# A change to a kernel

A Trainium2 kernel in raw Bass. Each change is traced through the code before it is run; then its result is given, and at the end why.

## The inputs

From the reference program:

~~~python
kernel_name = 'mk_hybrid_d2_jaxref_r8_af8f7c'
~~~

The reference program's inputs, by name, type and shape:

~~~text
L0_attn_a_x: float32 [4, 1024, 128]
L0_attn_a_W_in: float32 [512, 128]
L0_attn_a_conv_w: float32 [256, 4]
L0_attn_a_conv_b: float32 [256]
L0_attn_a_W_xproj: float32 [33, 256]
L0_attn_a_A_log: float32 [16]
L0_attn_a_D_param: float32 [256]
L0_attn_a_W_out: float32 [128, 256]
L0_attn_b_qkv_weight: float32 [384, 128]
L0_attn_b_proj_weight: float32 [128, 128]
L0_attn_b_proj_bias: float32 [128]
L0_ffn_router_W: float32 [128, 15]
L0_ffn_router_b: float32 [15]
L0_ffn_sW1: float32 [128, 128]
L0_ffn_sb1: float32 [128]
L0_ffn_sW2: float32 [128, 128]
L0_ffn_sb2: float32 [128]
L0_ffn_eW1: float32 [15, 128, 128]
L0_ffn_eb1: float32 [15, 128]
L0_ffn_eW2: float32 [15, 128, 128]
L0_ffn_eb2: float32 [15, 128]
L1_attn_a_Wq: float32 [128, 128]
L1_attn_a_Wk: float32 [128, 128]
L1_attn_a_Wv: float32 [128, 128]
L1_attn_a_Wbeta: float32 [64, 128]
L1_attn_a_bbeta: float32 [64]
L1_attn_a_Wmix: float32 [64, 128]
L1_attn_a_bmix: float32 [64]
L1_attn_a_Wout: float32 [128, 128]
L1_attn_a_bout: float32 [128]
L1_attn_a_ln_g: float32 [128]
L1_attn_a_ln_b: float32 [128]
L1_attn_b_W_qkv: float32 [384, 128]
L1_attn_b_b_qkv: float32 [384]
L1_attn_b_W_o: float32 [128, 128]
L1_attn_b_b_o: float32 [128]
L1_ffn_router_W: float32 [128, 15]
L1_ffn_router_b: float32 [15]
L1_ffn_sW1: float32 [128, 128]
L1_ffn_sb1: float32 [128]
L1_ffn_sW2: float32 [128, 128]
L1_ffn_sb2: float32 [128]
L1_ffn_eW1: float32 [15, 128, 128]
L1_ffn_eb1: float32 [15, 128]
L1_ffn_eW2: float32 [15, 128, 128]
L1_ffn_eb2: float32 [15, 128]
~~~

## The kernel

This version passes the check below. Parts that the changes do not touch are left out, as marked.

~~~python
from contextlib import ExitStack
import numpy as np
import concourse.bass as bass
from concourse import mybir
P = 128
BATCH, SEQ = 4, 1024
TILES = BATCH * SEQ // P
TPB = SEQ // P
GT = 4
BLK = GT * P
BLOCKS = TILES // GT
LN_EPS = 1e-5
# ... lines 13 to 20 left out
    def __init__(self, eng, sem, base=0):
        self.eng, self.sem, self.base, self.n = eng, sem, base, 0
# ... lines 23 to 26 left out
class Banks:
    def __init__(self, psum):
        self.psum, self.taken = psum, 0
    def take(self, *dims):
        n = int(np.prod(dims)) // BLK
        banks = self.psum[:, self.taken:self.taken + n, :].rearrange("p n k -> p (n k)")
        self.taken += n
        letters = " ".join("abcd"[:len(dims)])
        return banks.rearrange(f"p ({letters}) -> p {letters}", **dict(zip("abcd", dims)))
# ... lines 36 to 80 left out
def select_parts():
    sel = np.zeros((P, 2, 2, P), np.float32)
    for c in range(P):
        head, d = c % 32 // 8, c % 8
        for i, parts in enumerate(((0, 1, 0), (0, 0, 1))):
            for k, part in enumerate(parts):
# ... lines 87 to 113 stand in the diff
        ins.then_inc(self.stat_link, 1)
    def aggregate(self, dve, q, negate=False):
        dve.wait_ge(self.stat_link, 2 * q + 1)
# ... lines 117 to 120 left out
        dve.wait_ge(self.stat_link, 2 * q + 2)
        if negate:
            self.nc.vector.tensor_scalar(self.mv[:, :, 0], self.mv[:, :, 0], -1.0, None, ALU.mult)
        self.nc.vector.tensor_scalar_add(self.mv[:, :, 1], self.mv[:, :, 1], LN_EPS).then_inc(self.stats_ready, 1)
    def invert(self, pool, q):
        pool.wait_ge(self.stats_ready, q + 1)
# ... lines 127 to 133 stand in the diff
            dve.wait_ge(xn_used, q)
        for j in range(GT):
            ins = self.nc.vector.tensor_scalar(self.xn[:, j, :], self.x[:, tile(j), :], self.mv[:, j, 0:1],
                                               self.rstd[:, j:j + 1], ALU.subtract, ALU.mult)
        ins.then_inc(self.xn_ready, 1)
    def transpose(self, pe, q):
        pe.wait_ge(self.xn_ready, q + 1)
        pe.wait_ge(self.xt_ready, q)
        for j in range(GT):
            ins = pe.transpose(self.xt_ps[:, j, :], self.xn[:, j, :], self.const["ident"][:, :])
        ins.then_inc(self.xt_ps_ready, 1)
    def copy(self, act, q, p, xt_used=None):
        act.wait_ge(self.xt_ps_ready, q + 1)
        if xt_used is not None:
            act.wait_ge(*xt_used)
        self.nc.scalar.copy(self.xt[:, p, :], self.xt_ps[:, :, :]).then_inc(self.xt_ready, 1)
NS = 16
SW = 32
DI = 2 * P
HALVES = 2
CONV = 4
CHUNK = 32
CHUNKS = P // CHUNK
# ... lines 157 to 162 left out
def mamba_stage(nc, x, const, w, loads, name):
    with ExitStack() as ctx:
        def sb(n, shape, dt=F32):
            return ctx.enter_context(nc.sbuf_tensor(f"{name}_{n}", shape, dt))
        def sem(n):
            return nc.alloc_semaphore(f"{name}_{n}")
# ... lines 169 to 176 left out
def mamba_scan(nc, x, const, w, loads, name, y, gate, xc, flag, coef_dram):
    with ExitStack() as ctx:
        def sb(n, shape, dt=F32):
            return ctx.enter_context(nc.sbuf_tensor(f"{name}_{n}", shape, dt))
        def sem(n):
            return nc.alloc_semaphore(f"{name}_{n}")
        banks = Banks(const["psum"])
        tr_ps = banks.take(GT, P)
        ring_ps = banks.take(2, BATCH, P)
        small_ps = banks.take(BLK)
        g_ps = tr_ps
# ... lines 188 to 194 stand in the diff
        tc = sb("tc", [P, HALVES, BATCH, P])
# ... lines 196 to 223 left out
        tc_done, xc2_ready, xc_ready, kept = sem("tc_done"), sem("xc2_ready"), sem("xc_ready"), sem("kept")
# ... lines 225 to 228 left out
        h_ready, hm_ready, y_ready, y_copied = sem("h_ready"), sem("hm_ready"), sem("y_ready"), sem("y_copied")
# ... lines 230 to 233 left out
        block = ctx.enter_context(nc.Block())
# ... lines 235 to 242 left out
        def _(sp):
            for copies, loaded in (x_first, x_rest, later):
                for dst, src in copies:
                    sp.dma_start(dst, src).then_inc(loaded, 16)
            for tt in range(TPB):
                sp.wait_ge(out_coef_ready, tt + 1)
                sp.dma_start(coef_dram[slice(tt * P, (tt + 1) * P), :], out_coef[:, :, :, :]).then_inc(coef_stored, 16)
            sp.wait_ge(coef_stored, 16 * TPB)
# ... lines 251 to 277 left out
            def tokens(a, tr_free):
                pe.wait_ge(norm.xn_ready, a + 1)
                pe.wait_ge(gt_ready, tr_free)
                for j in range(BATCH):
                    ins = pe.transpose(tr_ps[:, j, :], norm.xn[:, j, :], const["ident"][:, :])
                ins.then_inc(norm.xt_ps_ready, 1)
                pe.wait_ge(norm.xt_ready, a + 1)
# ... lines 285 to 577 left out
def mamba_steps(nc, name, y, xc, flag, coef_dram):
    with ExitStack() as ctx:
# ... lines 580 to 585 left out
        block = ctx.enter_context(nc.Block())
        PIECES = SEQ // STEP_ROWS
        @block.sync
        def _(sp):
            failed = sp.value_load(flag[0:1, 0:1], min_val=0, max_val=1)
            with sp.If(failed > 0):
                with sp.Fori(0, PIECES) as n:
                    sp.wait_ge(rows_used, n)
                    src = coef_dram[bass.ds(n * STEP_ROWS, STEP_ROWS), :]
                    sp.dma_start(rows[:, :, :, :, :].rearrange("p t k b s -> p t (k b s)"),
                                 src.unsqueeze(0).to_broadcast([P, STEP_ROWS, 3 * BATCH * NS])).then_inc(rows_loaded, 16)
        @block.vector
        def _(dve):
            failed = dve.value_load(flag[0:1, 0:1], min_val=0, max_val=1)
            with dve.If(failed > 0):
# ... lines 601 to 603 left out
                with dve.Fori(0, PIECES) as n:
# ... lines 605 to 619 left out
                    nc.vector.tensor_copy(hx[:, 0, 0, 0:1], rows[:, 0, 0, 0, 0:1]).then_inc(rows_used, 1)
# ... lines 621 to 628 stand in the diff
        o_ready, added = (nc.alloc_semaphore(f"{name}_{n}") for n in ("o_ready", "added"))
        block = ctx.enter_context(nc.Block())
        @block.vector
        def _(dve):
# ... lines 633 to 645 left out
            def add(q):
                dve.wait_ge(o_ready, q + 1)
                xq = x[:, q * GT:(q + 1) * GT, :]
                nc.vector.tensor_tensor(xq, o_ps[:, q % OUT_BANKS, :, :], xq, ALU.add).then_inc(added, 1)
            mix(0)
            mix(1)
# ... lines 652 to 658 stand in the diff
                pe.wait_ge(mixed_ready, q + 1)
                if q >= OUT_BANKS:
                    pe.wait_ge(added, q - OUT_BANKS + 1)
                for j in range(GT):
                    for i in range(HALVES):
# ... lines 664 to 676 stand in the diff
        def sem(n):
            return nc.alloc_semaphore(f"{name}_{n}")
# ... lines 679 to 694 stand in the diff
# ... lines 695 to 697 left out
        h_ready, relu_done, y_ready, acc_done = sem("h_ready"), sem("relu_done"), sem("y_ready"), sem("acc_done")
        dve_link = sem("dve_link")
        cw_one, w1_high, w1_ready = sem("cw_one"), sem("w1_high"), sem("w1_ready")
        logit_used, cw_link, b2_high, b2_ready = sem("logit_used"), sem("cw_link"), sem("b2_high"), sem("b2_ready")
        xt_high, xt_split = sem("xt_high"), sem("xt_split")
        W1_PIECES = (0, 4, 8, NE)
        block = ctx.enter_context(nc.Block())
# ... lines 705 to 709 left out
            def _(sp):
                for dst, src in fetch[0]:
                    sp.dma_start(dst, src).then_inc(fetch[1], 16)
# ... lines 713 to 715 left out
            def _(sp):
                for g in range(BLOCKS):
                    sp.wait_ge(acc_done, NE * (g + 1) + Y_BANKS - 1)
                    rows = slice(g * GT, (g + 1) * GT)
                    sp.dma_start(out[:, rows, :], x[:, rows, :]).then_inc(stored, 16)
                sp.wait_ge(stored, 16 * BLOCKS)
        @block.gpsimd
        def _(pool):
            def split_x(q, p):
                pool.wait_ge(xt_high, q + 1)
                pool.wait_ge(norm.xt_ready, q + 1)
# ... lines 727 to 746 stand in the diff
            sem_loaded, count = loaded
            pe.wait_ge(sem_loaded, count)
            def route(q, p):
                pe.wait_ge(norm.xt_ready, q + 1)
                pe.wait_ge(logit_used, q)
                pe.wait_ge(cwt_ready, q)
                for j in range(GT):
                    ins = pe.matmul(logit_ps[:, j, 0:E], norm.xt[:, p, j * P:(j + 1) * P], w["router"][:, :],
                                    start=True, stop=True)
                ins.then_inc(logit_ready, 1)
            def transpose_cw(q, p):
                pe.wait_ge(cw_ready, q + 1)
                pe.wait_ge(cwt_ready, q)
                for j in range(GT):
                    ins = pe.transpose(cwt_ps[0:B2_ROWS, j, :], cw_parts[:, p, j, :], const["ident"][:, :])
# ... lines 762 to 775 stand in the diff
                pe.wait_ge(relu_done, NE * g + e + 2)
# ... lines 777 to 783 stand in the diff
                                  start=(j == 0), stop=False, skip_group_check=True)
                for j in range(GT):
                    ins = pe.matmul(y_ps[:, e % Y_BANKS, j, :], h[:, e % H_RING, j * P:(j + 1) * P], w["w2"][:, e, :],
                                    start=(e != E), stop=True, skip_group_check=True)
                ins.then_inc(y_ready, 1)
            def body(g, p, more):
# ... lines 790 to 796 stand in the diff
                    if e == 2:
                        transpose_cw(g, p)
                    if more and e == 6:
                        route(g + 1, 1 - p)
                if more:
                    up(g + 1, 1 - p, 0)
# ... lines 803 to 812 stand in the diff
            act.wait_ge(loaded[0], loaded[1])
            def copy_x(q, p):
                act.wait_ge(norm.xt_ps_ready, q + 1)
                nc.scalar.copy(xt_parts[:, p, 0, :], norm.xt_ps[:, :, :]).then_inc(xt_high, 1)
                norm.copy(act, q, p)
# ... lines 818 to 825 left out
            def copy_cwt(q, p):
                act.wait_ge(cwt_ps_ready, q + 1)
                nc.scalar.copy(cwt[:, p, :], cwt_ps[0:B2_ROWS, :, :]).then_inc(cwt_ready, 1)
            def body(g, p, more):
                for e in range(2, NE):
# ... lines 831 to 836 stand in the diff
                        copy_cwt(g, p)
# ... lines 838 to 847 stand in the diff
            blocks(body)
        @block.vector
        def _(dve):
# ... lines 851 to 885 left out
            def add_expert(g, p, e):
                dve.wait_ge(y_ready, NE * g + e + H_RING)
                dve.wait_ge(acc_done, NE * g + e + Y_BANKS - 1)
                for j in range(GT):
                    xg = x[:, g * GT + j, :]
                    ins = nc.vector.scalar_tensor_tensor(xg, y_ps[:, e % Y_BANKS, j, :], cw[:, p, j, e:e + 1], xg,
# ... lines 892 to 898 stand in the diff
                for e in range(NE):
# ... lines 900 to 904 left out
                    if more and e == 11:
# ... lines 906 to 926 stand in the diff
def linear_attention_stage(nc, x, const, w, loaded, name):
    with ExitStack() as ctx:
        def sb(n, shape, dt=F32):
            return ctx.enter_context(nc.sbuf_tensor(f"{name}_{n}", shape, dt))
# ... lines 931 to 937 stand in the diff
        nd_ps = banks.take(GT, 2 * P)
        y_ps = banks.take(GT, P)
# ... lines 940 to 951 left out
        y_ready, x_done = sem("y_ready"), sem("x_done")
        block = ctx.enter_context(nc.Block())
        @block.gpsimd
        def _(pool):
            pool.wait_ge(*loaded)
            def bias(q):
                pool.wait_ge(norm.xn_ready, q + 1)
# ... lines 959 to 969 stand in the diff
            def project_in(q):
                p = q % BPB
                pe.wait_ge(norm.xt_ready, q + 1)
# ... lines 973 to 1002 left out
            def project_out(q):
                pe.wait_ge(rt_ready, q + 1)
# ... lines 1005 to 1011 stand in the diff
# ... lines 1012 to 1014 left out
            for q in range(0, BLOCKS, BPB):
# ... lines 1016 to 1025 left out
                project_out(q)
# ... lines 1027 to 1033 stand in the diff
        def _(act):
            act.wait_ge(one_set, 1)
            def copy_x(q):
                norm.copy(act, q, q % BPB, (q_ready, q - 1) if q >= BPB else None)
            def features(q):
                act.wait_ge(kv_ps_ready, q + 1)
                act.wait_ge(vk_added, q)
                for half in range(2):
                    tiles = slice(half * GT // 2, (half + 1) * GT // 2)
                    nc.scalar.activation(kv[:, tiles, 0:2 * P], kv_ps[:, tiles, :], ACT.Relu).then_inc(kv_ready, 1)
                act.wait_ge(q_ready, q + 1)
                if q >= BPB:
                    act.wait_ge(nd_ready, q - 1)
                nc.scalar.activation(qt[:, q % BPB, :], q_ps[:, :], ACT.Relu).then_inc(qt_ready, 1)
            def copy_ratio(q):
                act.wait_ge(rt_ps_ready, q + 1)
# ... lines 1050 to 1063 stand in the diff
                if more:
                    features(q + 3)
# ... lines 1066 to 1071 stand in the diff
                norm.scale(dve, q)
            def heads(b):
                dve.wait_ge(vk_added, BPB * (b + 1))
                if b:
                    dve.wait_ge(nd_ready, BPB * b)
# ... lines 1077 to 1092 left out
            def add(q):
                dve.wait_ge(y_ready, q + 1)
# ... lines 1095 to 1101 stand in the diff
            for q in range(0, BLOCKS, BPB):
                more = q + BPB < BLOCKS
                if more:
                    norm.statistics(dve, q + 3)
                divide(q)
# ... lines 1107 to 1116 stand in the diff
                add(q + 1)
# ... lines 1118 to 1132 left out
def retention_stage(nc, x, const, w, loaded, name, fetch=None):
    with ExitStack() as ctx:
        def sb(n, shape, dt=F32):
            return ctx.enter_context(nc.sbuf_tensor(f"{name}_{n}", shape, dt))
        def sem(n):
# ... lines 1138 to 1144 stand in the diff
        den_ps, mix_ps = small_ps[:, 0:DECAYS, :], small_ps[:, DECAYS, :]
# ... lines 1146 to 1149 left out
        shift = sb("shift", [P, GT])
# ... lines 1151 to 1172 left out
        weights_ready, shift_ready, res_ready = sem("weights_ready"), sem("shift_ready"), sem("res_ready")
# ... lines 1174 to 1180 left out
        y_ready, z_ready, z_link, z_stats_ready = sem("y_ready"), sem("z_ready"), sem("z_link"), sem("z_stats_ready")
        z_rstd_ready, z_shift_ready, zn_ready = sem("z_rstd_ready"), sem("z_shift_ready"), sem("zn_ready")
        gained, x_done = sem("gained"), sem("x_done")
        block = ctx.enter_context(nc.Block())
        if fetch is not None:
            @block.sync
            def _(sp):
                for dst, src in fetch[0]:
                    sp.dma_start(dst, src).then_inc(fetch[1], 16)
        @block.gpsimd
        def _(pool):
            pool.wait_ge(*loaded)
            def invert(q):
                norm.invert(pool, q)
                pool.wait_ge(norm.rstd_ready, q + 1)
                nc.gpsimd.tensor_tensor(shift[:, :], norm.mv[:, :, 0], norm.rstd[:, :], ALU.mult).then_inc(shift_ready, 1)
# ... lines 1197 to 1214 left out
            def z_power(q):
                pool.wait_ge(z_stats_ready, q + 1)
                nc.gpsimd.tensor_tensor(z_rstd[:, :], z_mv[:, :, 1], const["minus_half"][:, 0:GT],
# ... lines 1218 to 1230 stand in the diff
                if i:
# ... lines 1232 to 1236 left out
        def _(pe):
            pe.wait_ge(*loaded)
            pe.wait_ge(weights_ready, 3)
            def tokens(q):
                if q >= 3:
                    pe.wait_ge(z_ready, q - 2)
                norm.transpose(pe, q)
# ... lines 1244 to 1279 left out
            def spread(q):
                pe.wait_ge(rd_ready, q + 1)
                for m in range(DECAYS):
# ... lines 1283 to 1285 left out
                                        start=True, stop=True)
# ... lines 1287 to 1293 stand in the diff
                    for m in range(DECAYS):
# ... lines 1295 to 1301 stand in the diff
            mix_logits(0)
# ... lines 1303 to 1307 left out
            for i in range(BLOCKS):
# ... lines 1309 to 1312 left out
                if i + 1 < BLOCKS:
                    ring(i + 1, VALUES[0])
# ... lines 1315 to 1322 stand in the diff
                spread(i)
            project(BLOCKS - 1)
        @block.scalar
        def _(act):
            act.wait_ge(*loaded)
            act.wait_ge(weights_ready, 3)
            def scale(q):
                act.wait_ge(shift_ready, q + 1)
                if q:
# ... lines 1332 to 1338 stand in the diff
                for i in range(DECAYS):
# ... lines 1340 to 1380 left out
            def scale_z(q):
                act.wait_ge(z_shift_ready, q + 1)
                if q:
                    act.wait_ge(x_done, q)
                for j in range(GT):
                    ins = nc.scalar.activation(zn[:, j, :], z[:, j, :], ACT.Identity,
                                               scale=z_rstd[:, j:j + 1], bias=z_shift[:, j:j + 1])
# ... lines 1388 to 1409 stand in the diff
                copy_den(i)
                copy_num(i, 1)
# ... lines 1412 to 1417 stand in the diff
            nc.vector.tensor_scalar(half_mix_b[:, :], w["mix_b"][:, 0:1], w["mix_b"][:, 1:2], 0.5, ALU.subtract, ALU.mult)\
                .then_inc(weights_ready, 1)
            nc.vector.tensor_scalar(half_b[:, :], w["b"][:, :], 0.5, None, ALU.mult).then_inc(weights_ready, 1)
            def statistics(q):
                norm.moments(dve, q)
                norm.aggregate(dve, q, negate=True)
# ... lines 1424 to 1466 left out
            def invert(q):
                dve.wait_ge(den_copied, q + 1)
                nc.vector.reciprocal(rd[:, :, :], rd[:, :, :]).then_inc(inverted, 1)
                dve.wait_ge(inverted, q + 1)
                dve.wait_ge(mix_ready, q + 1)
                nc.vector.tensor_tensor(rd[:, :, :], rd[:, :, :], mix[:, q % 2, :, :], ALU.mult).then_inc(rd_ready, 1)
# ... lines 1473 to 1495 left out
            def finish(q):
                dve.wait_ge(zn_ready, q + 1)
                nc.vector.tensor_tensor(zn[:, :, :], zn[:, :, :], w["ln_g"][:, :].unsqueeze(1).to_broadcast([P, GT, P]),
                                        ALU.mult).then_inc(gained, 1)
# ... lines 1500 to 1512 stand in the diff
                    divide(i - 1)
# ... lines 1514 to 1531 left out
HEADS, HD = 16, 8
# ... lines 1533 to 1537 left out
E_STEPS = 2 * sum(n for _, n in KTS)
# ... lines 1539 to 1550 left out
M_JOBS = len(max_jobs())
# ... lines 1552 to 1555 left out
def softmax_events():
# ... lines 1557 to 1563 stand in the diff
    units = []
    for u in range(UNITS):
        b, t = divmod(u, HT)
        at = [[] for _ in range(E_STEPS)]
        def put(*pairs):
            for n, ev in pairs:
                at[n].append(ev)
# ... lines 1571 to 1594 left out
        if b < BATCH - 1:
            q = BPB * (b + 1)
            if t == 1:
                put((2, ("stat", q)), (5, ("scale", q)), (6, ("xt", q)), (8, ("qk", q, 0)), (10, ("qk", q, 1)),
                    (12, ("stat", q + 1)), (15, ("scale", q + 1)), (16, ("v", q)), (17, ("xt", q + 1)),
                    (19, ("qk", q + 1, 0)), (21, ("qk", q + 1, 1)))
            if t == 2:
# ... lines 1602 to 1607 stand in the diff
    end = [("oev", UNITS - 1, 1), ("otr", UNITS - 1, 1)] + output_events(BATCH - 1)
# ... lines 1609 to 1612 left out
def softmax_stage(nc, x, const, w, loaded, name):
    with ExitStack() as ctx:
        def sb(n, shape, dt=F32):
            return ctx.enter_context(nc.sbuf_tensor(f"{name}_{n}", shape, dt))
        def sem(n):
            return nc.alloc_semaphore(f"{name}_{n}")
        banks = Banks(const["psum"])
        e_ps = banks.take(2, 2, BLK)
# ... lines 1621 to 1627 stand in the diff
        causal = sb("causal", [P, P], F32R)
        full = sb("full", [P, BLK])
        parts = sb("parts", [P, 2, 2, SEQ], F32R)
# ... lines 1631 to 1637 left out
        shift = sb("shift", [P, BLK])
# ... lines 1639 to 1645 stand in the diff
            sem("misc_ready"), sem("misc_used"), sem("spare_used"), sem("low_ready"), sem("bias_added"))
# ... lines 1647 to 1666 left out
        def freed(*ev):
            return used_by(*ev), uses_ahead(*ev) + 1
# ... lines 1669 to 1690 left out
        block = ctx.enter_context(nc.Block())
        @block.gpsimd
        def _(pool):
            pool.wait_ge(*loaded)
            def event(kind, *at):
# ... lines 1696 to 1700 left out
                if kind == "own":
                    u, p = at
                    if u > 0:
                        pool.wait_ge(*freed("st", *divmod(u, HT), 1, p))
                        if u >= 3:
                            pool.wait_ge(score_ready, E_STEPS * (u - 2))
# ... lines 1707 to 1713 stand in the diff
# ... lines 1714 to 1734 left out
        def _(pe):
# ... lines 1736 to 1772 left out
            def event(kind, *at):
# ... lines 1774 to 1777 left out
                if kind == "xt":
                    q, = at
                    pe.wait_ge(norm.xn_ready, q + 1)
                    for j in range(GT):
                        ins = pe.transpose(ps[:, j, :], norm.xn[:, j, :], const["ident"][:, :])
# ... lines 1783 to 1792 stand in the diff
                if kind == "st":
                    b, t, i, p = at
                    pe.wait_ge(low_ready, lows[BPB * b + p, i] + 1)
# ... lines 1796 to 1901 left out
        def _(dve):
            dve.wait_ge(*loaded)
# ... lines 1904 to 1919 stand in the diff
                    q, = at
                    dve.wait_ge(misc_ready, place["v", q] + 1)
                    dve.wait_ge(ones_set, min(q // BPB, 1) + 1)
# ... lines 1923 to 1965 left out
                if kind == "y":
                    b, p = at
                    q = BPB * b + p
                    dve.wait_ge(misc_ready, place["y", b, p] + 1)
# ... lines 1970 to 1975 stand in the diff
def for_all(row):
    return row.to_broadcast([P] + list(row.shape)[1:])
def hybrid_kernel(nc, arrays, out):
    with ExitStack() as ctx:
        early = ctx.enter_context(ExitStack())
        def resident(prefix, ctx=ctx):
# ... lines 1982 to 1996 left out
        x = ctx.enter_context(nc.sbuf_tensor("x", [P, TILES, P], F32))
        load_weights = ctx.enter_context(nc.semaphore("load_weights"))
# ... lines 1999 to 2004 stand in the diff
        lin, lin_copies = resident("lin_", early)
        tokens = arrays["x"].rearrange("b (t p) c -> p b t c", p=P)
        homes = x[:, :, :].rearrange("p (b t) c -> p b t c", b=BATCH)
# ... lines 2008 to 2014 stand in the diff
        later = ffn0_copies + lin_copies
        load_x_first, load_x_rest = ctx.enter_context(nc.semaphore("load_x_first")), ctx.enter_context(nc.semaphore("load_x_rest"))
        load_first = ctx.enter_context(nc.semaphore("load_first"))
        loads = ((x_first, load_x_first), (x_rest, load_x_rest), (weights_first, load_first),
                 (weights_rest, load_weights), (later, load_rest))
        have_rest = (load_rest, 16 * len(later))
        def stage(build, *args, **kwargs):
            with nc.cleanup_on_exit():
                build(nc, *args, **kwargs)
        stage(mamba_stage, x, const, mamba, loads, "mamba")
        ret, ret_copies = resident("ret_", early)
        layer1 = ret_copies + soft_copies
        ffn1_copies = [(dst, for_all(arrays["ffn1_" + n]) if n in ROW_FOR_ALL else arrays["ffn1_" + n])
                       for n, (dst, _) in zip(ffn0, ffn0_copies)]
        load_layer1 = ctx.enter_context(nc.semaphore("load_layer1"))
# ... lines 2030 to 2038 stand in the diff
        stage(softmax_stage, x, const, soft, have_layer1, "soft")
        stage(ffn_stage, x, const, ffn0, have_ffn1, "ffn1b", out=out.rearrange("b (t p) c -> p (b t) c", p=P))
# ... lines 2041 to 2045 left out
        w1 = np.concatenate([a[p + "eW1"], a[p + "sW1"][None]])
# ... lines 2047 to 2055 left out
    mamba = {
        "in": t(a[m + "W_in"]).reshape(P, 2 * HALVES, P),
        "conv_w": a[m + "conv_w"].reshape(HALVES, d_half, CONV).transpose(1, 0, 2),
        "conv_b": t(a[m + "conv_b"].reshape(HALVES, d_half)),
        "xproj": t(a[m + "W_xproj"]).reshape(HALVES, d_half, NDBL).transpose(1, 0, 2),
        "a_log": a[m + "A_log"][None],
# ... lines 2062 to 2095 left out
def kernel(**inputs):
# ... lines 2097 to 2100 left out
    arrays = {n: nc.dram_tensor("in_" + n, v.shape, mybir.dt.from_np(v.dtype), kind="ExternalInput").ap()
# ... lines 2102 to 2106 left out
~~~

## The check

Each version is built for the chip and then run in the instruction-level simulator with its race detector on. The run must end, and the outputs must be finite and agree with the reference within bounds. A version can fail by a data race, a semaphore race, a deadlock, NaN or inf, wrong values, a read of memory that it has not written, or a refusal by the build. The simulator fills memory that was never written with NaN and refuses most reads of bytes that still belong to an earlier tile. The race detector takes semaphore waits and drains, with what follows from them, as order. Queue order serves between TensorE's matmuls and transposes, except in the row-tile case below; on another engine it does not order a compute instruction's write after an earlier compute instruction's read, whatever the distance. It also counts as data races, when nothing orders them, two engines on one PSUM bank and 32-partition quadrant, reads included; two matmuls from different row tiles of one tiling mode into one bank and quadrant; and two Pool instructions in which different Q7 cores both read or both write the same 16 partitions, the cores being counted from each operand's start partition. A wait on an engine's compute instruction covers its earlier compute instructions. Most reads of SBUF or PSUM bytes last written under another tensor's name are refused, padding included.

## Change 1, to the kernel above

~~~diff
--- before.py
+++ after.py
@@ -87,27 +87,25 @@
                 sel[c, i, part, 32 * head + 8 * (k + 1) + d] = 1.0
     return sel
 class Prenorm:
-    def __init__(self, nc, ctx, const, x, name, xt_ps, parities=2):
+    def __init__(self, nc, const, x, name, xt_ps):
         self.nc, self.const, self.x = nc, const, x
-        def sb(n, shape):
-            return ctx.enter_context(nc.sbuf_tensor(f"{name}_{n}", shape, F32))
         def sem(n):
             return nc.alloc_semaphore(f"{name}_{n}")
-        self.stats = sb("stats", [P, GT, 6])
-        self.mv = sb("mv", [P, GT, 2])
-        self.rstd = sb("rstd", [P, GT])
-        self.pause = sb("pause", [1, 4])
-        self.xn = sb("xn", [P, GT, P])
-        self.xt = sb("xt", [P, parities, BLK])
+        self.stats, self.mv, self.rstd, self.pause, self.xn, self.xt = const["norm"]
         self.xt_ps = xt_ps
         self.stat_link, self.stats_ready = sem("stat_link"), sem("stats_ready")
         self.rstd_ready, self.xn_ready = sem("rstd_ready"), sem("xn_ready")
         self.xt_ps_ready, self.xt_ready = sem("xt_ps_ready"), sem("xt_ready")
+    def resume(self, dve):
+        done = ((self.xt_ready, 1), (self.xn_ready, 1), (self.xt_ps_ready, 1), (self.rstd_ready, 1),
+                (self.stat_link, 2), (self.stats_ready, 1))
+        for i, (sem, count) in enumerate(done):
+            self.nc.vector.memset(self.pause[:, 4 + i:5 + i], 0.0).then_inc(sem, count)
     def statistics(self, dve, q, tile=None):
         self.moments(dve, q, tile)
         self.aggregate(dve, q)
     def moments(self, dve, q, tile=None):
-        tile = tile or (lambda j: q * GT + j)
+        tile = tile or (lambda j: q % BLOCKS * GT + j)
         dve.wait_ge(self.xn_ready, q)
         for j in range(GT):
             ins = self.nc.vector.bn_stats(self.stats[:, j, :], self.x[:, tile(j), :])
@@ -127,7 +125,7 @@
         self.nc.gpsimd.tensor_tensor(self.rstd[:, :], self.mv[:, :, 1], self.const["minus_half"][:, 0:GT],
                                      ALU.pow).then_inc(self.rstd_ready, 1)
     def scale(self, dve, q, tile=None, xn_used=None, xn_free=None):
-        tile = tile or (lambda j: q * GT + j)
+        tile = tile or (lambda j: q % BLOCKS * GT + j)
         dve.wait_ge(self.rstd_ready, q + 1)
         dve.wait_ge(xn_free if xn_free is not None else self.xt_ps_ready, q)
         if xn_used is not None:
@@ -188,7 +186,7 @@
         y_ps = banks.take(HALVES, BATCH, P)
         u_ps = banks.take(CHUNKS, DI)
         DBL, CUM, REST, SEL = 0, 160, 288, 416
-        norm = Prenorm(nc, ctx, const, x, name + "_n", parities=1, xt_ps=tr_ps)
+        norm = Prenorm(nc, const, x, name + "_n", xt_ps=tr_ps)
         xp = sb("xp", [P, HALVES, BATCH, CONV - 1 + P])
         tz = sb("tz", [P, HALVES, BATCH, P])
         cv = sb("cv", [P, HALVES, BATCH, P])
@@ -621,8 +619,10 @@
                     dve.wait_ge(rows_used, n + 1)
 def mamba_output(nc, x, const, w, name, y, gate, xc):
     with ExitStack() as ctx:
-        OUT_BANKS = 4
-        o_ps = Banks(const["psum"]).take(OUT_BANKS, GT, P)
+        OUT_BANKS, AHEAD = 4, BLOCKS - 3
+        banks = Banks(const["psum"])
+        o_ps = banks.take(OUT_BANKS, GT, P)
+        ahead = Prenorm(nc, const, x, name + "_a", xt_ps=banks.take(GT, P))
         mixed = ctx.enter_context(nc.sbuf_tensor(f"{name}_mixed", [P, 2, HALVES, BLK], F32))
         half_y = ctx.enter_context(nc.sbuf_tensor(f"{name}_half_y", [P, HALVES, BLK], F32))
         gated, mixed_ready = (nc.alloc_semaphore(f"{name}_{n}") for n in ("gated", "mixed_ready"))
@@ -652,7 +652,18 @@
             for q in range(BLOCKS):
                 if q + 2 < BLOCKS:
                     mix(q + 2)
+                if q == AHEAD:
+                    dve.wait_ge(added, 1)
+                    ahead.statistics(dve, 0)
+                if q == AHEAD + 1:
+                    ahead.scale(dve, 0)
                 add(q)
+        @block.gpsimd
+        def _(pool):
+            ahead.invert(pool, 0)
+        @block.scalar
+        def _(act):
+            ahead.copy(act, 0, 0)
         @block.tensor
         def _(pe):
             for q in range(BLOCKS):
@@ -664,13 +675,15 @@
                         ins = pe.matmul(o_ps[:, q % OUT_BANKS, j, :], mixed[:, q % 2, i, j * P:(j + 1) * P],
                                         w["out"][:, i, :], start=(i == 0), stop=(i == HALVES - 1))
                 ins.then_inc(o_ready, 1)
+                if q == BLOCKS - 1:
+                    ahead.transpose(pe, 0)
 E = 15
 NE = E + 1
 TOPK = 3
 Y_BANKS = 4
 H_RING = 4
 B2_ROWS = 96
-def ffn_stage(nc, x, const, w, loaded, name, out=None, fetch=None):
+def ffn_stage(nc, x, const, w, loaded, name, split=True, parts=None, out=None, fetch=None):
     with ExitStack() as ctx:
         def sb(n, shape, dt=F32):
             return ctx.enter_context(nc.sbuf_tensor(f"{name}_{n}", shape, dt))
@@ -679,16 +692,16 @@
         banks = Banks(const["psum"])
         h_ps = banks.take(2, BLK)
         y_ps = banks.take(Y_BANKS, GT, P)
-        norm = Prenorm(nc, ctx, const, x, name + "_n", xt_ps=banks.take(GT, P))
+        norm = Prenorm(nc, const, x, name + "_n", xt_ps=banks.take(GT, P))
         logit_ps = banks.take(GT, P)
         cwt_ps = logit_ps
         xt_parts = sb("xt_parts", [P, 2, 2, BLK], F32R)
-        w1_parts = sb("w1_parts", [P, 2, NE, P], F32R)
+        w1_parts, b2_parts = parts or (tuple(sb(n, [P, NE, P], F32R) for n in ("w1_high", "w1_low")),
+                                       sb("b2_parts", [B2_ROWS, P], F32R))
         h = sb("h", [P, H_RING, BLK])
         cw = sb("cw", [P, 2, GT, NE])
         cw_parts = sb("cw_parts", [P, 2, GT, B2_ROWS])
         cwt = sb("cwt", [B2_ROWS, 2, BLK], F32R)
-        b2_parts = sb("b2_parts", [B2_ROWS, P], F32R)
         top = sb("top", [P, GT])
         prob = sb("prob", [P, GT, E + 8 - TOPK])
         left = sb("left", [P, GT, E + 8 - TOPK])
@@ -727,20 +740,19 @@
                 nc.gpsimd.tensor_tensor(xt_parts[:, p, 1, :], norm.xt[:, p, :], xt_parts[:, p, 0, :], ALU.subtract)\
                     .then_inc(xt_split, 1)
             def body(g, p, more):
+                if more or out is None:
+                    norm.invert(pool, g + 1)
                 if more:
-                    norm.invert(pool, g + 1)
                     split_x(g + 1, 1 - p)
             def low_w1(i):
                 some = slice(W1_PIECES[i], W1_PIECES[i + 1])
                 pool.wait_ge(w1_high, min(i, 1) + 1)
-                nc.gpsimd.tensor_tensor(w1_parts[:, 1, some, :], w["w1"][:, some, :], w1_parts[:, 0, some, :],
+                nc.gpsimd.tensor_tensor(w1_parts[1][:, some, :], w["w1"][:, some, :], w1_parts[0][:, some, :],
                                         ALU.subtract).then_inc(w1_ready, 1)
-            low_w1(0)
-            norm.invert(pool, 0)
-            pool.wait_ge(norm.xn_ready, 1)
-            low_w1(1)
             split_x(0, 0)
-            low_w1(2)
+            if split:
+                for i in range(len(W1_PIECES) - 1):
+                    low_w1(i)
             blocks(body)
         @block.tensor
         def _(pe):
@@ -762,14 +774,14 @@
                 ins.then_inc(cwt_ps_ready, 1)
             def up(g, p, e):
                 pe.wait_ge(relu_done, NE * g + e)
-                if e in W1_PIECES:
+                if split and e in W1_PIECES:
                     pe.wait_ge(w1_ready, W1_PIECES.index(e) + 1)
                 if e == 0:
                     pe.wait_ge(xt_high, g + 1)
                 for n, (i, j) in enumerate(((0, 0), (1, 0), (0, 1))):
                     if e == 0 and j == 1:
                         pe.wait_ge(xt_split, g + 1)
-                    ins = pe.matmul(h_ps[:, e % 2, :], w1_parts[:, i, e, :], xt_parts[:, p, j, :],
+                    ins = pe.matmul(h_ps[:, e % 2, :], w1_parts[i][:, e, :], xt_parts[:, p, j, :],
                                     start=(n == 0), stop=(n == 2))
                 ins.then_inc(h_ready, 1)
             def down(g, p, e):
@@ -777,7 +789,8 @@
                 pe.wait_ge(acc_done, NE * g + e)
                 if e == E:
                     pe.wait_ge(cwt_ready, g + 1)
-                    pe.wait_ge(b2_ready, 1)
+                    if split:
+                        pe.wait_ge(b2_ready, 1)
                 for j in range(GT):
                     if e == E:
                         pe.matmul(y_ps[:, e % Y_BANKS, j, :], cwt[:, p, j * P:(j + 1) * P], b2_parts[:, :],
@@ -790,7 +803,7 @@
                 for e in range(2, NE, 2):
                     up(g, p, e)
                     up(g, p, e + 1)
-                    if more and e == 4:
+                    if e == 4 and (more or out is None):
                         norm.transpose(pe, g + 1)
                     down(g, p, e - 2)
                     down(g, p, e - 1)
@@ -803,10 +816,9 @@
                     up(g + 1, 1 - p, 1)
                 down(g, p, E - 1)
                 down(g, p, E)
-            norm.transpose(pe, 0)
+            route(0, 0)
             up(0, 0, 0)
             up(0, 0, 1)
-            route(0, 0)
             blocks(body)
         @block.scalar
         def _(act):
@@ -831,6 +843,8 @@
                     relu(g, e)
                     if more and e == 5:
                         copy_x(g + 1, 1 - p)
+                    if e == 5 and not more and out is None:
+                        norm.copy(act, BLOCKS, 0)
                     if more and e == 11:
                         exp(g + 1)
                     if e == 5:
@@ -838,10 +852,12 @@
                 if more:
                     relu(g + 1, 0)
                     relu(g + 1, 1)
-            for some in (slice(0, W1_PIECES[1]), slice(W1_PIECES[1], NE)):
-                nc.scalar.copy(w1_parts[:, 0, some, :], w["w1"][:, some, :]).then_inc(w1_high, 1)
-            nc.scalar.copy(b2_parts[:, :], w["b2"][:, :]).then_inc(b2_high, 1)
-            copy_x(0, 0)
+            act.wait_ge(norm.xt_ready, 1)
+            nc.scalar.copy(xt_parts[:, 0, 0, :], norm.xt[:, 0, :]).then_inc(xt_high, 1)
+            if split:
+                for some in (slice(0, W1_PIECES[1]), slice(W1_PIECES[1], NE)):
+                    nc.scalar.copy(w1_parts[0][:, some, :], w["w1"][:, some, :]).then_inc(w1_high, 1)
+                nc.scalar.copy(b2_parts[:, :], w["b2"][:, :]).then_inc(b2_high, 1)
             relu(0, 0)
             relu(0, 1)
             exp(0)
@@ -892,7 +908,7 @@
                                                          ALU.mult, ALU.add)
                 ins.then_inc(acc_done, 1)
             def body(g, p, more):
-                if more:
+                if more or out is None:
                     norm.statistics(dve, g + 1)
                     norm.scale(dve, g + 1)
                 dve.wait_ge(cw_ready, g + 1)
@@ -906,21 +922,21 @@
                         largest(g + 1)
                     if more and e == 13:
                         combine_weights(g + 1, 1 - p)
-            norm.statistics(dve, 0)
+            norm.resume(dve)
             nc.vector.memset(prob[:, :, E:E + 8 - TOPK], -1.0)
             nc.vector.memset(cw[:, :, :, E:NE], 1.0)
             nc.vector.memset(cw_parts[:, :, :, :], 0.0).then_inc(cw_one, 1)
             for i, (count, start) in enumerate(((relu_done, 1), (y_ready, H_RING - 1), (acc_done, Y_BANKS - 1))):
                 nc.vector.memset(norm.pause[:, i + 1:i + 2], 0.0).then_inc(count, start)
-            norm.scale(dve, 0)
             dve.wait_ge(cw_one, 1)
             shift(0)
             probabilities(0)
             largest(0)
             combine_weights(0, 0)
-            dve.wait_ge(b2_high, 1)
-            nc.vector.tensor_tensor(b2_parts[64:B2_ROWS, :], w["b2"][64:B2_ROWS, :], b2_parts[64:B2_ROWS, :],
-                                    ALU.subtract).then_inc(b2_ready, 1)
+            if split:
+                dve.wait_ge(b2_high, 1)
+                nc.vector.tensor_tensor(b2_parts[64:B2_ROWS, :], w["b2"][64:B2_ROWS, :], b2_parts[64:B2_ROWS, :],
+                                        ALU.subtract).then_inc(b2_ready, 1)
             blocks(body)
 LIN_EPS = 1e-15
 BPB = BLOCKS // BATCH
@@ -931,7 +947,7 @@
         def sem(n):
             return nc.alloc_semaphore(f"{name}_{n}")
         banks = Banks(const["psum"])
-        norm = Prenorm(nc, ctx, const, x, name + "_n", xt_ps=banks.take(GT, P))
+        norm = Prenorm(nc, const, x, name + "_n", xt_ps=banks.take(GT, P))
         q_ps = banks.take(BLK)
         kv_ps = banks.take(GT, 2 * P)
         vk_ps = banks.take(BLK)
@@ -959,11 +975,9 @@
                 tiles = x[:, q * GT:(q + 1) * GT, :]
                 nc.gpsimd.tensor_tensor(tiles, tiles, w["proj_row"][:, :].unsqueeze(1).to_broadcast([P, GT, P]),
                                         ALU.add).then_inc(bias_added, 1)
-            norm.invert(pool, 0)
-            for q in range(1, BLOCKS):
+            for q in range(1, BLOCKS + 1):
                 norm.invert(pool, q)
                 bias(q - 1)
-            bias(BLOCKS - 1)
         @block.tensor
         def _(pe):
             pe.wait_ge(*loaded)
@@ -1005,7 +1019,6 @@
                 for j in range(GT):
                     ins = pe.matmul(y_ps[:, j, :], rt[:, j * P:(j + 1) * P], w["proj"][:, :], start=True, stop=True)
                 ins.then_inc(y_ready, 1)
-            norm.transpose(pe, 0)
             project_in(0)
             norm.transpose(pe, 1)
             state(0)
@@ -1027,7 +1040,7 @@
                 if more:
                     state(q + 3)
                 transpose_ratio(q + 1)
-                if q + 4 < BLOCKS:
+                if q + 4 <= BLOCKS:
                     norm.transpose(pe, q + 4)
                 project_out(q + 1)
         @block.scalar
@@ -1050,14 +1063,13 @@
                 if q:
                     act.wait_ge(y_ready, q)
                 nc.scalar.copy(rt[:, :], y_ps[:, :, :]).then_inc(rt_ready, 1)
-            copy_x(0)
             features(0)
             copy_x(1)
             features(1)
             for q in range(0, BLOCKS, BPB):
                 more = q + BPB < BLOCKS
+                copy_x(q + 2)
                 if more:
-                    copy_x(q + 2)
                     features(q + 2)
                     copy_x(q + 3)
                 copy_ratio(q)
@@ -1066,6 +1078,7 @@
                 copy_ratio(q + 1)
         @block.vector
         def _(dve):
+            norm.resume(dve)
             nc.vector.memset(kv[:, :, 2 * P:2 * P + 1], 1.0).then_inc(one_set, 1)
             def normalise(q):
                 norm.statistics(dve, q)
@@ -1095,7 +1108,6 @@
                 dve.wait_ge(bias_added, q + 1)
                 xq = x[:, q * GT:(q + 1) * GT, :]
                 nc.vector.tensor_tensor(xq, y_ps[:, :, :], xq, ALU.add).then_inc(x_done, 1)
-            normalise(0)
             normalise(1)
             normalise(2)
             heads(0)
@@ -1107,10 +1119,11 @@
                 if more:
                     norm.scale(dve, q + 3)
                 divide(q + 1)
-                if q + 4 < BLOCKS:
+                if q + 4 <= BLOCKS:
+                    dve.wait_ge(x_done, 1 if q + 4 == BLOCKS else 0)
                     norm.statistics(dve, q + 4)
                 add(q)
-                if q + 4 < BLOCKS:
+                if q + 4 <= BLOCKS:
                     norm.scale(dve, q + 4)
                 if more:
                     heads(q // BPB + 1)
@@ -1138,7 +1151,7 @@
             return nc.alloc_semaphore(f"{name}_{n}")
         banks = Banks(const["psum"])
         y_ps = banks.take(GT, P)
-        norm = Prenorm(nc, ctx, const, x, name + "_n", xt_ps=y_ps)
+        norm = Prenorm(nc, const, x, name + "_n", xt_ps=y_ps)
         ring_ps = banks.take(2, 2, BLK)
         num_ps = banks.take(DECAYS, BLK)
         small_ps = banks.take(4, P)
@@ -1218,13 +1231,13 @@
                                         ALU.pow).then_inc(z_rstd_ready, 1)
                 pool.wait_ge(z_rstd_ready, q + 1)
                 nc.gpsimd.tensor_tensor(z_shift[:, :], z_mv[:, :, 0], z_rstd[:, :], ALU.mult).then_inc(z_shift_ready, 1)
-            invert(0)
+            nc.gpsimd.memset(shift[:, :], 0.0).then_inc(shift_ready, 1)
             keep(0)
             invert(1)
             rotate(0)
             keep(1)
             for i in range(BLOCKS):
-                if i + 2 < BLOCKS:
+                if i + 2 <= BLOCKS:
                     invert(i + 2)
                 if i + 1 < BLOCKS:
                     rotate(i + 1)
@@ -1287,7 +1300,7 @@
                     ins.then_inc(spread_ready, 1)
             def project(q):
                 pe.wait_ge(ym_ready, q + 1)
-                pe.wait_ge(norm.xt_ready, min(q + 3, BLOCKS))
+                pe.wait_ge(norm.xt_ready, min(q + 3, BLOCKS + 1))
                 if q:
                     pe.wait_ge(z_ready, q)
                 for j in range(GT):
@@ -1295,7 +1308,6 @@
                         ins = pe.matmul(y_ps[:, j, :], ym[:, m, j * P:(j + 1) * P], w["out"][:, :],
                                         start=(m == 0), stop=(m == DECAYS - 1))
                 ins.then_inc(y_ready, 1)
-            tokens(0)
             ring(0, ROPE_A)
             ring(0, ROPE_B)
             ring(0, DECAY)
@@ -1315,8 +1327,9 @@
                     mix_logits(i + 1)
                     ring(i + 1, VALUES[1])
                 sums(i, 0)
+                if i + 2 <= BLOCKS:
+                    tokens(i + 2)
                 if i + 2 < BLOCKS:
-                    tokens(i + 2)
                     ring(i + 2, ROPE_A)
                     ring(i + 2, ROPE_B)
                 sums(i, 1)
@@ -1332,7 +1345,7 @@
                     act.wait_ge(norm.xt_ps_ready, q)
                     act.wait_ge(res_ready, q)
                 for j in range(GT):
-                    ins = nc.scalar.activation(norm.xn[:, j, :], x[:, q * GT + j, :], ACT.Identity,
+                    ins = nc.scalar.activation(norm.xn[:, j, :], x[:, q % BLOCKS * GT + j, :], ACT.Identity,
                                                scale=norm.rstd[:, j:j + 1], bias=shift[:, j:j + 1])
                 ins.then_inc(norm.xn_ready, 1)
             def decays(a):
@@ -1388,22 +1401,20 @@
                 ins.then_inc(zn_ready, 1)
             def copy_x(q):
                 norm.copy(act, q, q % 2)
-            scale(0)
-            copy_x(0)
             scale(1)
             decays(0)
             mixture(0)
             exponentials(0)
             copy_x(1)
             for i in range(BLOCKS):
-                if i + 2 < BLOCKS:
+                if i + 2 <= BLOCKS:
                     scale(i + 2)
                 if i + 1 < BLOCKS:
                     decays(i + 1)
                     mixture(i + 1)
                     exponentials(i + 1)
                 copy_num(i, 0)
-                if i + 2 < BLOCKS:
+                if i + 2 <= BLOCKS:
                     copy_x(i + 2)
                 if i:
                     scale_z(i - 1)
@@ -1412,6 +1423,7 @@
             scale_z(BLOCKS - 1)
         @block.vector
         def _(dve):
+            norm.resume(dve)
             nc.vector.memset(eps[:, :], DEN_EPS)
             dve.wait_ge(*loaded)
             nc.vector.tensor_tensor(mix_w[:, :], w["mix"][:, 0, :], w["mix"][:, 1, :], ALU.subtract).then_inc(weights_ready, 1)
@@ -1500,13 +1512,13 @@
                 dve.wait_ge(gained, q + 1)
                 xq = x[:, q * GT:(q + 1) * GT, :]
                 nc.vector.tensor_tensor(xq, xq, zn[:, :, :], ALU.add).then_inc(x_done, 1)
-            statistics(0)
             statistics(1)
             rope(0)
             features(0)
             for i in range(BLOCKS):
                 if i:
-                    if i + 2 < BLOCKS:
+                    if i + 2 <= BLOCKS:
+                        dve.wait_ge(x_done, i - 1)
                         statistics(i + 2)
                     if i + 1 < BLOCKS:
                         rope(i + 1)
@@ -1557,7 +1569,7 @@
     first, second = stack_events(0, 0), stack_events(0, 1)
     def maxima(a, b):
         return [("m", 0, j) for j in range(a, b)]
-    start = [("stat", 0), ("scale", 0), ("pad", 0), ("xt", 0), ("stat", 1), ("scale", 1), ("qk", 0, 1), ("qk", 0, 0)]
+    start = [("pad", 0), ("stat", 1), ("scale", 1), ("qk", 0, 1), ("qk", 0, 0)]
     start += [first[0], ("own", 0, 0), ("v", 0), first[1]]
     start += [("xt", 1)] + maxima(0, 4) + [("qk", 1, 1)] + maxima(4, 8) + [("qk", 1, 0)] + maxima(8, M_FIRST)
     start += [first[2], ("v", 1), second[0], ("sh", 0, 0), first[3], ("own", 0, 1)]
@@ -1602,6 +1614,8 @@
                 put(*zip((6, 8, 10, 15), stack_events(b + 1, 0)), (17, ("v", q + 1)))
             if t == 3:
                 put(*zip((6, 8, 10, 15), stack_events(b + 1, 1)), *zip((17, 19, 21, 22), stack_events(b + 1, 2)))
+        elif t == 1:
+            put((2, ("stat", BLOCKS)), (5, ("scale", BLOCKS)), (6, ("xt", BLOCKS)))
         if u + 2 < UNITS:
             put((9, ("own", u + 2, 0)), (16, ("own", u + 2, 1)))
         units.append(at)
@@ -1621,7 +1635,7 @@
         m_ps = banks.take(2, BLK)
         o_ps = banks.take(BLK)
         misc_ps = banks.take(GT, P)
-        norm = Prenorm(nc, ctx, const, x, name + "_n", parities=1, xt_ps=misc_ps)
+        norm = Prenorm(nc, const, x, name + "_n", xt_ps=misc_ps)
         xt = norm.xt[:, 0, :]
         sel = sb("sel", [P, HT, 2, 2, P], F32R)
         ident = sb("ident", [P, P], F32R)
@@ -1639,7 +1653,7 @@
         o_sb = sb("o_sb", [P, BLK])
         rsum = sb("rsum", [P, GT, HT])
         ao = sb("ao", [P, TPB, HEADS, HD])
-        aot = sb("aot", [P, BLK])
+        aot = norm.xt[:, 1, :]
         own_first, own_ready, top_ready = sem("own_first"), sem("own_ready"), sem("top_ready")
         sel_ready, pads_set, ones_set = sem("sel_ready"), sem("pads_set"), sem("ones_set")
         misc_ready, misc_used, spare_used, low_ready, bias_added = (
@@ -1707,7 +1721,7 @@
                         own_rows(nc.gpsimd, u, p, own_ready)
                 if kind == "stat":
                     norm.invert(pool, at[0])
-                if kind == "bias" or kind == "scale" and at[0] >= BPB:
+                if kind == "bias" or kind == "scale" and BPB <= at[0] < BLOCKS:
                     q, = at
                     pool.wait_ge(norm.xn_ready, q + 1)
                     tiles = x[:, q * GT:(q + 1) * GT, :]
@@ -1783,10 +1797,10 @@
                     ins.then_inc(misc_ready, 1)
                 if kind == "qk":
                     q, i = at
-                    pe.wait_ge(*freed("xt", q))
+                    pe.wait_ge(*(freed("xt", q) if q else (norm.xt_ready, 1)))
                     pe.matmul(ps[:, :, :], w["qk"][:, i, :], xt, start=True, stop=True).then_inc(misc_ready, 1)
                 if kind == "v":
-                    pe.wait_ge(*freed("xt", *at))
+                    pe.wait_ge(*(freed("xt", *at) if at[0] else (norm.xt_ready, 1)))
                     for j in range(GT):
                         ins = pe.matmul(ps[:, j, :], xt[:, j * P:(j + 1) * P], w["v"][:, :], start=True, stop=True)
                     ins.then_inc(misc_ready, 1)
@@ -1904,16 +1918,18 @@
             def event(kind, *at):
                 if kind == "stat":
                     q, = at
+                    if q == BLOCKS:
+                        dve.wait_ge(*freed("y", 0, 0))
                     norm.statistics(dve, q)
-                    if q == 0:
+                    if q == 1:
                         nc.vector.memset(neg[:, :, :, :], 0.0).then_inc(pads_set, 1)
                 if kind == "scale":
                     q, = at
                     dve.wait_ge(norm.rstd_ready, q + 1)
-                    if q:
+                    if q > 1:
                         dve.wait_ge(misc_ready, place["xt", q - 1] + 1)
                     for j in range(GT):
-                        ins = nc.vector.tensor_scalar(norm.xn[:, j, :], x[:, q * GT + j, :], norm.mv[:, j, 0:1],
+                        ins = nc.vector.tensor_scalar(norm.xn[:, j, :], x[:, q % BLOCKS * GT + j, :], norm.mv[:, j, 0:1],
                                                       norm.rstd[:, j:j + 1], ALU.subtract, ALU.mult)
                     ins.then_inc(norm.xn_ready, 1)
                 if kind == "v":
@@ -1970,6 +1986,7 @@
                     dve.wait_ge(bias_added, q + 1)
                     xq = x[:, q * GT:(q + 1) * GT, :]
                     nc.vector.tensor_tensor(xq, misc_ps[:, :, :], xq, ALU.add).then_inc(misc_used, 1)
+            norm.resume(dve)
             run(event, lambda u, n: None)
             for ev in END:
                 event(*ev)
@@ -1999,6 +2016,9 @@
         load_rest = ctx.enter_context(nc.semaphore("load_rest"))
         const, const_copies = resident("const_")
         const["psum"] = ctx.enter_context(nc.psum_tensor("psum", [P, 8, BLK], F32))
+        const["norm"] = tuple(ctx.enter_context(nc.sbuf_tensor("norm_" + n, shape, F32)) for n, shape in (
+            ("stats", [P, GT, 6]), ("mv", [P, GT, 2]), ("rstd", [P, GT]), ("pause", [1, 10]), ("xn", [P, GT, P]),
+            ("xt", [P, 2, BLK])))
         ffn0, ffn0_copies = resident("ffn0_")
         soft, soft_copies = resident("soft_")
         mamba, mamba_copies = resident("mamba_", early)
@@ -2008,7 +2028,7 @@
         x_first = [(homes[:, b, 0:2, :], tokens[:, b, 0:2, :]) for b in range(BATCH)]
         x_rest = [(homes[:, b, 2:TPB, :], tokens[:, b, 2:TPB, :]) for b in range(BATCH)]
         weights = const_copies + mamba_copies
-        names = [n for n in const if n != "psum"] + list(mamba)
+        names = [n for n in const if n not in ("psum", "norm")] + list(mamba)
         early_names = ("ident", "minus_half", "in", "a_log", "conv_w", "conv_b")
         weights_first = [c for n, c in zip(names, weights) if n in early_names]
         weights_rest = [c for n, c in zip(names, weights) if n not in early_names]
@@ -2030,9 +2050,13 @@
         load_ffn1 = ctx.enter_context(nc.semaphore("load_ffn1"))
         have_ffn1 = (load_ffn1, 16 * len(ffn1_copies))
         have_layer1 = (load_layer1, 16 * len(layer1))
-        stage(ffn_stage, x, const, ffn0, have_rest, "ffn0a", fetch=(layer1, load_layer1))
+        kept = ctx.enter_context(ExitStack())
+        parts0 = (tuple(kept.enter_context(nc.sbuf_tensor("ffn0_" + n, [P, NE, P], F32R)) for n in ("w1_high", "w1_low")),
+                  kept.enter_context(nc.sbuf_tensor("ffn0_b2_parts", [B2_ROWS, P], F32R)))
+        stage(ffn_stage, x, const, ffn0, have_rest, "ffn0a", parts=parts0, fetch=(layer1, load_layer1))
         stage(linear_attention_stage, x, const, lin, have_rest, "lin")
-        stage(ffn_stage, x, const, ffn0, have_rest, "ffn0b")
+        stage(ffn_stage, x, const, ffn0, have_rest, "ffn0b", parts=parts0, split=False)
+        kept.close()
         stage(retention_stage, x, const, ret, have_layer1, "ret", fetch=(ffn1_copies, load_ffn1))
         early.close()
         stage(ffn_stage, x, const, ffn0, have_ffn1, "ffn1a")
~~~

### Trace

1. Inventory, in diff order.
 - `Prenorm`: buffers come from `const["norm"]` (stats, mv, rstd, pause, xn, xt). `resume` makes six DVE memsets on `pause[4..9]`. Tiles use `q % BLOCKS`.
 - Mamba scan uses the shared norm, with xt of two parities.
 - `mamba_output` adds `ahead` on PSUM bank 4, plus Pool and ACT blocks.
 - `ffn_stage` gains `split` and `parts`. It runs statistics, invert, scale, transpose and copy for block 8, and its prologue is removed or reordered.
 - Linear attention, retention and softmax drop block 0 and add block 8. Retention gets a `shift` memset. Softmax sets `aot = norm.xt[:, 1, :]`.
 - Top level: resident norm tensors, a changed `names` filter, and the `kept` stack.

2. Counts from `resume`. It gives xt_ready 1, xn_ready 1, xt_ps_ready 1, rstd_ready 1, stat_link 2 and stats_ready 1, which is what one block leaves. `moments(1)` waits xn_ready 1. `aggregate(1)` waits stat_link 3, then 4. `invert(1)` waits stats_ready 2, `scale(1)` rstd_ready 2, `transpose(1)` xn_ready 2 and xt_ready 1, and `copy(1)` xt_ps_ready 2. For block 8 each of these is 9. The chain supplies 1 + 8 increments of each.

3. Can a later ACT or Pool increment meet a wait meant for `resume`? Pool's first rstd_ready increment waits stats_ready 2, which follows the last memset in DVE order. The first ACT xt_ready increment follows PE's `xt_ready >= 1`. In retention, ACT increments xn_ready only after `xt_ps_ready >= 1`, whose memset comes after the xn_ready one. Each has one possible source at the threshold.

4. `pause` is `[1, 10]`. `resume` writes 4 to 9 and ffn writes 1 to 3, so no bytes overlap and the bound holds.

5. Mamba output. BLOCKS = 8, so AHEAD = 5. At q=5 DVE waits `added >= 1`, so x block 0 is final, and statistics run. Pool inverts on stats_ready 1. At q=6 `scale(0)` waits rstd_ready 1. PE transposes after its q=7 matmuls, which need only `mix(7)`, issued at q=5, and `added >= 4`. `transpose(0)` then waits xn_ready 1. Banks 0 to 3 are o_ps and bank 4 is the transpose, so ACT's read of bank 4 meets no matmul bank; the Trainium skill's PSUM page makes bank and quadrant the collision unit. No cycle appears.

6. ffn prologue. ACT copies xt to xt_parts after xt_ready 1, then w1 in two pieces, then b2. Pool `split_x(0,0)` waits xt_high 1, then runs the three `low_w1` pieces (w1_high 1, 2, 2). PE routes, then `up(0,0,0)` waits w1_ready 1. Nothing ACT does before `relu` needs PE. The DVE b2 wait follows `combine_weights(0, 0)`, but ACT copies b2 before `exp(0)`, so there is no cycle.

7. ffn last block, g=7, p=1. DVE `statistics(8)` reads tiles 0 to 3. Were their writes awaited on the same engine? `add_expert(6, p, 15)` waited acc_done 96+15+3 = 114, far past block 0's experts. Pool inverts 8. PE `transpose(8)` waits xn_ready 9 and xt_ready 8 (1 + copies 1 to 7).
 ACT's copy at e=5 writes parity 0. Its old readers are `route(6)`, earlier in PE order than `transpose(8)`, and `split_x(6)`, which PE awaited through xt_split in `up(6, 0, 0)`. The xt_ps_ready 9 wait carries both. With `out` given, all five pieces are skipped together.

8. `split=False` in ffn0b. `w1_parts` and `b2_parts` keep the names `ffn0_w1_high`, `ffn0_w1_low` and `ffn0_b2_parts`, written in ffn0a, whose `split` is true. The w1_ready and b2_ready waits are gone, and so are the writers. ffn0's source weights are overwritten only in retention's fetch. Both ffn1 stages allocate and split anew.

9. `kept` opens after `ret_` was placed in `early` and closes before it, so release is last in, first out. The parts cost 16 KiB + 512 bytes through the linear stage, and the norm tensors about 6.2 KiB. The total cannot be formed from the printed lines.

10. Linear attention. Pool runs invert(1), bias(0) … invert(8), bias(7). `bias(0)` needs xn_ready 1, from `resume`. At q=4 DVE waits `x_done >= 1`, satisfied by `add(0)`, and runs statistics(8). `invert(8)` needs no bias. PE `transpose(8)` at q=4 waits xt_ready 8: ACT's `copy_x(7)` in its q=4 trip precedes `copy_ratio(4)`. `copy_x(8)` at q=6 waits q_ready 7, the same two-block spacing. `bias(7)` comes after invert(8), still before `add(7)`'s wait of 8.

11. Retention `shift`: is the Pool memset ordered before `invert(1)` rewrites it? `invert(1)` first waits `rstd_ready >= 2`, met by Pool's own later pow, and a wait on an instruction covers earlier ones. Ordered. `scale(1)` waits shift_ready 2 = memset + invert(1). `keep(0)` stays while `scale(0)` goes; if it reads xn, block 0's xn lies in the shared `norm_xn` from ffn0b's `scale(8)`.

12. Retention tail. `tokens(8)` at i=6 waits z_ready 6. `project(6)` and `project(7)` wait `min(q+3, 9)` = 9 = 1 + copies 1 to 8, so y_ps is not overwritten before ACT reads it. `scale(8)` waits res_ready 8, one per block. DVE `wait_ge(x_done, i - 1)`: at i=2 it needs finish(0), at i=6 finish(0..4). Would that hang? It needs finish(i-2) inside trip i-1. `divide(i-1)` stands in trip i, so finish(i-1) may follow there, but the loop's tail is left out. ACT's `scale_z(i-1)` in trip i waits x_done i-1, which fits. This point stays undecided, with no printed contradiction.

13. Softmax. `qk` and `v` for q=0 wait xt_ready 1. `scale(1)` drops the misc_ready wait, and its xn readers lie in the previous stage. `stat(8)` comes at b=3, t=1, after `freed("y", 0, 0)`. `xt(8)` needs xn_ready 9. The neg memset moves to stat(1), behind ("pad", 0) in the list. If another engine handles the pad it merely waits for DVE, whose stat(1) needs only xn_ready 1; the handler is left out. `aot` takes parity 1 while `xt` is parity 0, so they are disjoint.

14. Names. `names` drops both "psum" and "norm", so the zip with copies stays aligned. The next stage reads parity 0 of `norm_xt`, always last written under that name: mamba, ffn, linear, retention (8 % 2 = 0) and softmax all use parity 0.

15. Weighing. No certain fault follows. The riskiest new access is the block 8 copy over xt parity 0 in ffn, closed by xt_split and PE order through xt_ps_ready 9. The remaining doubts are the `x_done, i - 1` wait, the pad event and the space. The forecast is a pass.

Verdict before the run: it passes the check (chance of passing: 77 in 100).

### Result

The version failed with a semaphore race.

~~~text
SemaphoreRace: Activation (I-4612) increments semaphore 120:ffn0a_relu_done from 1 to 2 and is not ordered after PE (I-3097)'s wait for it >= 1, which can be met by DVE (I-5067) (incremented it to 1) and also by this update: on hardware the wait may pass after either.
~~~

## Trying a fix

In `ffn0a`, `up(0, 0, 1)` on PE waits `relu_done >= 1`, meant for DVE's starting memset. ACT's `relu(0, 0)` raises the count from 1 to 2 and needs only `up(0, 0, 0)`, so it follows neither that wait nor, any longer, the DVE increment. Before the change `copy_x(0, 0)` waited for PE's transpose, which waited for `norm.scale(dve, 0)`, issued after the starting memsets. The new `act.wait_ge(norm.xt_ready, 1)` is met by the first memset of `norm.resume(dve)`, which stands before them. A repair can order ACT's update after DVE's. Issuing the three starting memsets before `resume` does so without a new wait, and covers the starts of `y_ready` and `acc_done` and all four ffn stages.

~~~diff
--- before.py
+++ after.py
@@ -923,10 +923,10 @@
                     if more and e == 13:
                         combine_weights(g + 1, 1 - p)
+            for i, (count, start) in enumerate(((relu_done, 1), (y_ready, H_RING - 1), (acc_done, Y_BANKS - 1))):
+                nc.vector.memset(norm.pause[:, i + 1:i + 2], 0.0).then_inc(count, start)
             norm.resume(dve)
             nc.vector.memset(prob[:, :, E:E + 8 - TOPK], -1.0)
             nc.vector.memset(cw[:, :, :, E:NE], 1.0)
             nc.vector.memset(cw_parts[:, :, :, :], 0.0).then_inc(cw_one, 1)
-            for i, (count, start) in enumerate(((relu_done, 1), (y_ready, H_RING - 1), (acc_done, Y_BANKS - 1))):
-                nc.vector.memset(norm.pause[:, i + 1:i + 2], 0.0).then_inc(count, start)
             dve.wait_ge(cw_one, 1)
             shift(0)
~~~

ACT's and PE's first waits on `xt_ready >= 1` can be met only by `resume`'s first memset, which now follows the three starts in DVE order. Every later ACT increment of `relu_done` and PE increment of `y_ready` is thus ordered after them. Counts, bytes and space stay the same, and no wait is added. The remaining risk is a fault hidden in later stages, chiefly retention's `x_done` wait and softmax's pad event, whose surroundings are left out. Chance of passing: 82 in 100.

The patched version passed the check.

The run confirms that issuing the three starting memsets before `resume` removes the race; the patched version was not run on a chip. This cures the fault with real order and no new wait. In exchange, the release of `xt_ready` stands behind three more DVE memsets. That `relu(0, 0)` needs only `up(0, 0, 0)` was likely but unprinted, since the body of `relu` is left out. The message itself says that ACT's update was not ordered. An ACT wait for `relu_done >= 1` before `relu(0, 0)` would also order that update after the DVE start. It was not run, and by itself it covers only the start of `relu_done`, since those of `y_ready` and `acc_done` are issued after it.

## Why change 1 failed

For a wait for at least a count, an increment that the wait did not count is safe when it is ordered after the wait, or after the increments that the wait counted. The message applies this rule. Before the change ACT's first increment of `relu_done` met the second condition: `xn_ready`, raised by `norm.scale(dve, 0)`, stood behind the DVE starts and in front of PE's transpose and ACT's copy.

On a chip this race looks harmless by the code's arithmetic (not run). If the DVE increment is late, a given count means one more relu finished, so `up` and `down` only wait longer. The bodies of ACT's relu calls are not printed.

The trace in hindsight. Step 3 asked the right question, "Can a later ACT or Pool increment meet a wait meant for `resume`?", but only for the six semaphores of `resume`. The three older head starts, `((relu_done, 1), (y_ready, H_RING - 1), (acc_done, Y_BANKS - 1))`, stand in the hunk that removes `norm.scale(dve, 0)`. Step 4 checked only the bytes they write, and no step asked that question of their semaphores.

Step 6 listed the new prologue and tested it only for a cycle: "Nothing ACT does before `relu` needs PE". It did not ask which DVE instructions the new `xt_ready` wait still covers. In the failing version that wait covers nothing after the first memset of `resume`; in the patched version it covers all three starts.

Step 15 named the block 8 copy as the riskiest access, which is not where the check failed. Step 2 was loose in "For block 8 each of these is 9": `aggregate(8)` waits for `stat_link` 17 and 18, `moments(8)` for `xn_ready` 8 and `transpose(8)` for `xt_ready` 8, and the chain supplies 18 increments of `stat_link`. None of this causes the failure. The figures 114 for `acc_done`, 8 for `xt_ready` in step 7 and about 6.2 KiB for the norm tensors hold.

To carry over. When a change removes, replaces or reorders waits or work in a prologue, list every semaphore with a memset head start. For each, check that the other engine's first increment is still ordered after that memset, or else after every wait that the memset is meant to meet.
